# A change to a kernel

A Trainium2 kernel in raw Bass. Each change is traced through the code before it is run; then its result is given, and at the end why.

## The inputs

From the reference program:

~~~python
kernel_name = 'mk_xattn_ffn_d1_seqx_r2_bac3b0'
~~~

The reference program's inputs, by name, type and shape:

~~~text
x: float32 [8, 512, 512]
ctx_1024: float32 [8, 512, 512]
L0_xattn_W_proj: float32 [512, 512]
L0_xattn_b_proj: float32 [512]
L0_ffn_wf: float32 [512, 512]
L0_ffn_uf: float32 [512, 512]
L0_ffn_bf: float32 [512]
L0_ffn_wi: float32 [512, 512]
L0_ffn_ui: float32 [512, 512]
L0_ffn_bi: float32 [512]
L0_ffn_wc: float32 [512, 512]
L0_ffn_uc: float32 [512, 512]
L0_ffn_bc: float32 [512]
L0_ffn_wo: float32 [512, 512]
L0_ffn_uo: float32 [512, 512]
L0_ffn_bo: float32 [512]
L0_ffn_in_c: float32 [512]
~~~

## The kernel

This version passes the check below. Parts that the changes do not touch are left out, as marked.

~~~python
from contextlib import ExitStack
import concourse.bass as bass
from concourse import mybir
F32 = mybir.dt.float32
F32R = mybir.dt.float32r
ALU = mybir.AluOpType
ACT = mybir.ActivationFunctionType
P = 128
HEAD = 32
HPG = P // HEAD
WINDOW = 64
KEYS = P + 2 * WINDOW
EPS = 1e-5
NEG = -3.0e38
DMA = 16
def bass_xattn_ffn(nc, x, x_t, ctx_rows, ctx_t, w_proj, b_proj, w_gates, u_gates, biases, w_out, u_out, b_out, in_c,
                   out, x1_dram, x2_dram, x2t_dram, recip_dram):
    B, T, D = x.shape
    TT = T // P
    G = D // P
    SCALE = float(HEAD) ** -0.5
    NG = 3
    UNITS = NG * G
    TILES = B * TT
    SLOTS = TILES * G
    ALL_UNITS = B * UNITS
    KSTEPS = 2 * G
    KEY0 = [max(P * t - WINDOW, 0) for t in range(TT)]
    SEEN = [min(P * (t + 1) + WINDOW, T) - KEY0[t] for t in range(TT)]
    MASK0 = [WINDOW + KEY0[t] - (P * t - WINDOW) for t in range(TT)]
    MASKW = KEYS + 2 * WINDOW
    HALF_SEES = [[slice(max(P * t + WINDOW * (a - 1), 0) - KEY0[t], min(P * t + WINDOW * (a + 2), T) - KEY0[t])
                  for a in range(2)] for t in range(TT)]
    OWN0 = [P * t - KEY0[t] for t in range(TT)]
    BLK = 32
    SIDES = []
    for t in range(TT):
        blocks = [(0, 0, 0), (0, 1, BLK), (1, 1, BLK)] if t > 0 else []
        if t < TT - 1:
            right = OWN0[t] + P
            blocks += [(2, 2, right), (3, 2, right), (3, 3, right + BLK)]
        SIDES.append(blocks)
    SIDE_Q = [slice(WINDOW if t == 0 else 0, WINDOW if t == TT - 1 else P) for t in range(TT)]
    FIRST_CELL = G * TT + 3
    OWN_BANKS = FIRST_CELL + 1
    WHOLE = OWN_BANKS // G
    SENT = 2 * TT + 1
    FIRST_TWO = G * SENT
    TURNED_X = SENT + 2
    XR = 4
    PAIR = 2
    MOVED = [j for j in range(SENT - 1, TILES) if j % TT < TT - 1]
    def moved(n):
        return sum(j < n for j in MOVED)
    def moves_landed(n):
        return DMA * (P // BLK) * moved(n)
    def by_tensor(n):
        return n - moved(n)
    def split_by(n):
        return max([j + 1 for j in range(n) if j not in MOVED], default=0)
    chunks = [(gt, u, k) for gt in range(NG) for u in (1, 0) for k in range(0, G, PAIR)]
    NCH = len(chunks)
    cell_order = [(u, k) for u in range(2) for k in range(G)]
# ... lines 64 to 71 left out
    PER_SLOT = [len(o) // (TT * G) for o in orders]
    def v_loads(i):
        if G * i >= OWN_BANKS:
            return 1 + (i % TT > 0) + (i % TT < TT - 1)
        return 2
    steps = []
# ... lines 78 to 81 left out
    def cells(n):
        nonlocal cells_done
        for b, j in products[cells_done:cells_done + n]:
            u, _ = orders[b][j]
            steps.append(("cell", (b, j)))
            if j == last_of[b][u]:
                steps.append(("gate", UNITS * b + u))
                gates_due.append((cells_done + products[cells_done:].index((b, j)), ("blend", UNITS * b + u)))
            if b > 0 and j == state_read:
                renewals.extend(("state", G * b + m) for m in range(G - 1))
        cells_done += min(n, len(products) - cells_done)
    def gates(ago=0):
        steps.extend(late)
        late.clear()
        while gates_due and cells_done - gates_due[0][0] > ago:
            _, (kind, unit) = gates_due.pop(0)
            steps.append((kind, unit))
            b, u = unit // UNITS, unit % UNITS
            if u == UNITS - 1 or (b == 0 and u % NG == NG - 1):
                late.append(("state", G * b + u // NG))
    def renew():
        steps.extend(renewals)
        renewals.clear()
    def tile_steps(kind, i):
        if 0 <= i < TILES:
            steps.append((kind, i))
    steps += [("load_x", 0), ("load_k", 0), ("load_x", 1), ("load_v", 0), ("load_x", 2)]
    steps += [("load_k", 1), ("load_v", 1)]
    steps += [("ln1", 0), ("ln1b", 0), ("bias", 0), ("query", 0), ("query_out", 0)]
    steps += [("score", 0), ("ln1", 1), ("score", 1), ("exp", 0), ("recip", 0)]
    SPLIT_AT = {1: [0], 2: [1], G: [2, 3], 2 * G: [4, 5, 6], 3 * G: [7, 8, 9], 4 * G: [10, 11]}
    LOAD_AT = {0: [0, 1, 2], 1: [3], G - 1: [4], G: [5], G + 2: [6], G + 3: [7], 2 * G + 2: [8], 2 * G + 3: [9],
               3 * G: [10], 3 * G + 1: [11]}
    STATE_CHUNKS = [max(c for c in range(NCH) if chunks[c][:2] == (gt, 1)) for gt in range(NG)]
    row_at = {G + 1: 0, 3 * G + 1: 1, 4 * G + 1: 2}
    n = 0
    while cells_done < len(products):
        i, s = n // G, n % G
        if n >= FIRST_TWO:
# ... lines 121 to 126 left out
            if s == 2 and i - 1 in MOVED:
                if i - 2 in MOVED:
                    tile_steps("turn2_lo", i - 2)
                tile_steps("ln2b", i - 1)
            if s == 2 and i - 1 not in MOVED:
                tile_steps("turn2", i - 1)
            gates(2)
            steps.extend(("score", m) for m in ahead[:1])
            if s == 2 and i - 1 not in MOVED:
                tile_steps("turn2_lo", i - 1)
            steps.extend(("score", m) for m in ahead[1:])
# ... lines 138 to 148 left out
            else:
                tile_steps("mult", i)
            gates()
            renew()
            cells(3)
            steps.extend(("recip", m) for m in ahead[:1])
            if s == 0:
                tile_steps("resid", i - 1)
                tile_steps("stat2", i - 1)
            else:
                tile_steps("halves", i)
            steps.extend(("recip", m) for m in ahead[1:])
            if s == 0:
                tile_steps("send", i)
# ... lines 163 to 170 left out
                tile_steps("turn2_hi", i - 2)
            gates()
            cells(7)
            if s == 0 and i - 1 not in MOVED:
                if i - 2 in MOVED:
                    tile_steps("turn2_lo", i - 2)
                tile_steps("ln2b", i - 1)
            if s == 2:
                if i - 2 in MOVED:
                    tile_steps("keep_x2t", i - 2)
                if i + 2 < TILES:
                    steps.append(("norm_rows", i))
                if i - 1 in MOVED:
                    tile_steps("fetch_x2", i - 1)
                tile_steps("bias", i + 2)
            gates(3)
            steps.extend(("sides", m) for m in ahead[1:])
            renew()
            n += 2
            if n == SLOTS + G:
                steps.append(("load_out", 0))
            continue
        steps.extend(("load_w", c) for c in LOAD_AT.get(n, [])[:2])
        if n == 0:
            steps.append(("load_wp", 0))
        steps.extend(("load_w", c) for c in LOAD_AT.get(n, [])[2:])
        early = n <= FIRST_CELL
        if s == 1 and early:
            tile_steps("resid", i - 1)
        if n - 1 in row_at:
            steps.append(("column", row_at[n - 1]))
        if n < SLOTS:
            steps.append(("turn", n))
        if s == 1 and early:
            tile_steps("stat2", i - 1)
            steps.extend(("rest", c) for c in SPLIT_AT.get(n - 1, [])[1:2])
        if s == 3 and early:
            tile_steps("ln1", i + 2)
        if early and n not in row_at:
            steps.append(("exp", n + 1))
        elif not early:
            cells(2)
            if s > 0:
                tile_steps((None, "query", "turn2", "spread")[s], (None, i + 1, i - 1, i)[s])
        if n + 2 < SLOTS:
            steps.append(("score", n + 2))
        if s == 1:
            tile_steps("ln2b", i - 1)
        if s == 3 and i >= WHOLE:
            tile_steps("mult", i)
        if early:
            tile_steps(("proj", "query", "turn2", "spread")[s], (i - 1, i + 1, i - 1, i)[s])
        elif n + 1 < SLOTS:
            steps.append(("exp", n + 1))
        if s == 1:
            tile_steps("query_out", i + 1)
        if n in row_at:
            steps.append(("exp", n + 1))
        if n < SLOTS:
            steps.append(("value", n))
        if n in row_at:
            steps.append(("row", row_at[n]))
        gates()
        if n - 1 in row_at:
            steps.append(("column_sum", row_at[n - 1]))
        if s == 2:
            steps.extend(("rest", c) for c in SPLIT_AT.get(n - 2, [])[2:3])
        if n + 1 < SLOTS:
            steps.append(("recip", n + 1))
            if n + 1 >= OWN_BANKS:
                steps.append(("sides", n + 1))
        if s == 0:
            tile_steps("ln1b", i + 1)
            steps.extend(("rest", c) for c in SPLIT_AT.get(n, [])[0:1])
            tile_steps("bias", i + 1)
            if not early:
                tile_steps("proj", i - 1)
                tile_steps("resid", i - 1)
                tile_steps("stat2", i - 1)
            if i + 2 <= SENT:
                tile_steps("load_k", i + 2)
            tile_steps("load_v", i + 1) if i > 0 else None
        if s == 2:
            tile_steps("load_x", i + 3)
            if not early:
                tile_steps("ln1", i + 2)
        if s == 3 and early:
            tile_steps("mult", i)
        if s == 3 and i >= WHOLE:
            tile_steps("halves", i)
        if n == FIRST_TWO - 1:
            steps += [("exp", n + 2), ("recip", n + 2), ("sides", n + 2)]
            tile_steps("ln1b", i + 2)
            tile_steps("bias", i + 2)
        if FIRST_CELL <= n < FIRST_CELL + 2:
            steps.append(("split_proj", PAIR * (n - FIRST_CELL)))
        steps.extend(("split", c) for c in SPLIT_AT.get(n, []))
        if 0 < n < G:
            steps.extend(("rest", c) for c in SPLIT_AT.get(n, []))
        if n == 0:
            steps.append(("half_bias", 0))
            steps.append(("halve_c0", 0))
        if n >= FIRST_CELL:
            cells(PER_SLOT[min((n - FIRST_CELL) // (TT * G), B - 1)] - 2)
        renew()
        n += 1
        if n == SLOTS + G:
            steps.append(("load_out", 0))
    gates()
    renew()
    gates()
    RING = 8
    items = [(B - 1, 0), (B - 2, 0), (B - 1, 1)] + [("base", t) for t in range(TT)]
    items += [(B - 1, t) for t in range(2, TT)] + [(B - 2, t) for t in range(1, TT)]
    FIRST_BASE = items.index(("base", 0))
    items += [(b, t) for b in range(B - 3, -1, -1) for t in range(TT)]
    emptied = [j for j, it in enumerate(items) if it[0] == "base"] + [j for j, it in enumerate(items) if it[0] != "base"]
# ... lines 288 to 290 left out
    HALF = D // 2
    H_RING = 6
    with ExitStack() as ctx:
        def sb(name, shape, dt):
            return ctx.enter_context(nc.sbuf_tensor(name, shape, dt))
        def pb(name):
            return ctx.enter_context(nc.psum_tensor(name, [P, 512], F32))
        def sem(name):
            return ctx.enter_context(nc.semaphore(name))
        gate_w = sb("gate_w", [P, NG, 2, 2, G, D], F32R)
        state = sb("state", [P, G, T], F32)
        with nc.sbuf_tensor("early_w", [P, 2 * G, D], F32) as early_w:
            raw_w = [early_w[:, k:k + PAIR, :] for k in range(0, 2 * G, PAIR)]
        RAW = len(raw_w)
# ... lines 305 to 319 left out
        probs_t = sb("probs_t", [P, 2 * HPG, P], F32)
        recip = sb("recip", [P, G, P], F32)
        recip_row = recip[:, :, :].rearrange("p g q -> p (g q)")
        attn_hi = sb("attn_hi", [P, G, P], F32R)
        attn_lo = sb("attn_lo", [P, G, P], F32R)
        c0_cols = state_hi[:, 0, 0:P].rearrange("p (k n) -> p k n", n=HEAD)
        gate = sb("gate", [P, 2, T], F32)
        column_t = gate[:, 0, 0:P].rearrange("p (m n) -> p m n", n=HEAD)
        mask = sb("mask", [P, MASKW], F32)
        ident = sb("ident", [P, P], F32)
# ... lines 330 to 334 left out
        MEAN, RSTD = HPG * G, HPG * G + 6
# ... lines 336 to 338 left out
        invsum_t = sb("invsum_t", [P, HEAD], F32)
        bias = sb("bias", [P, NG, G], F32)
        first_bias = sb("first_bias", [P, NG, G], F32)
        c0 = sb("c0", [P, G], F32)
        half = sb("half", [P, 1], F32)
        st1 = sb("st1", [P, 2, 6], F32)
        st2 = sb("st2", [P, 2, 6], F32)
# ... lines 346 to 373 left out
        in_gate = sem("in_gate"); kept = sem("kept"); cell = sem("cell"); c_lo = sem("c_lo")
        bias_half = sem("bias_half"); c0_zero = sem("c0_zero"); c0_lo = sem("c0_lo")
        column_turned = sem("column_turned"); column_sum = sem("column_sum"); biased = sem("biased")
        out_lo = sem("out_lo"); emptied_ps = sem("emptied_ps"); last_summed = sem("last_summed")
        q_ready = sem("q_ready"); expd = sem("expd"); turned_a = sem("turned_a"); recip_out = sem("recip_out")
# ... lines 379 to 410 left out
        def need(eng, s, n):
            if n > 0:
                eng.wait_ge(s, n)
        @block.sync
        def _(sp):
# ... lines 416 to 420 left out
            def load_x1(first, last):
                for o in range(first, last):
                    b, t = outs[o]
                    sp.dma_start(x1_ring[o % X1_RING], x1_rows[TT * b + t]).then_inc(x1_in[o % X1_RING], DMA)
            for kind, i in steps:
# ... lines 426 to 449 left out
                if kind == "load_w":
                    gt, u, k = chunks[i]
                    rows = (u_gates if u else w_gates)[gt][k * P:(k + PAIR) * P, :]
                    need(sp, w_lo, PAIR * (i - RAW + 1))
                    sp.dma_start(raw_w[i % RAW], rows.rearrange("(k p) n -> p k n", p=P)).then_inc(w_in[i], DMA)
# ... lines 455 to 469 left out
                if kind == "send":
# ... lines 471 to 477 left out
                    rows = recip_dram[i, 0:HPG * G, :].rearrange("(h g) q -> h (g q)", h=HPG)
                    sp.dma_start(recip_row, rows.unsqueeze(1).to_broadcast([HPG, HEAD, D])).then_inc(recip_in, DMA)
                if kind == "norm_rows":
                    sp.wait_ge(recip_sent, DMA * (i - SENT + 1))
                    sp.wait_ge(x2_turned, by_tensor(i))
                    need(sp, x2_sent, DMA * moved(i))
                    sp.wait_ge(q_ready, i + 2)
                    for a, row in enumerate((MEAN + 2 * (i % 2), RSTD + i % 2)):
                        sp.dma_start(norm_rows[:, a, :], recip_dram[i, row, :].partition_broadcast(P))                          .then_inc(norm_in, DMA)
                if kind == "load_q":
                    sp.wait_ge(scored, G * i)
# ... lines 489 to 504 left out
                    load_x1(0, 4)
            def reload(b):
                for part in range(2):
                    sp.dma_start(x2t_home[b][:, part].bitcast(F32), x2t_dram[b, :, part]).then_inc(x2t_in[b], DMA)
            for r in range(2):
                sp.wait_ge(x2t_out[r], DMA * TT * (B // 2 - 1))
            sp.wait_ge(gate_sum, ALL_UNITS - 1)
            reload(B - 3)
            sp.wait_ge(out_lo, 2 * G)
            load_x1(4, 8)
            reload(B - 4)
            load_x1(8, X1_RING)
            sp.wait_ge(gate_sum, ALL_UNITS)
            reload(B - 5)
            reload(B - 6)
            for o in range(len(outs)):
                if o >= 1:
                    b, t = outs[o - 1]
                    sp.wait_ge(summed, o)
                    sp.dma_start(out_rows[TT * b + t], h_ring[(o - 1) % H_RING]).then_inc(stored[(o - 1) % H_RING], DMA)
                    load_x1(o - 1 + X1_RING, min(o + X1_RING, len(outs)))
                if o == 2 * TT + 1:
                    sp.wait_ge(out_sum, 3 * TT)
                    reload(1)
                    reload(0)
            last = len(outs) - 1
            b, t = outs[last]
            for c in range(2):
                cols = slice(HALF * c, HALF * (c + 1))
                sp.wait_ge(last_summed, c + 1)
                sp.dma_start(out_rows[TT * b + t][:, cols], h_ring[last % H_RING][:, cols])\
                  .then_inc(stored[last % H_RING], DMA)
            for r in range(H_RING):
                sp.wait_ge(stored[r], DMA * (len(range(r, len(outs), H_RING)) + (r == last % H_RING)))
        @block.gpsimd
        def _(pool):
            pool.memset(ident[:, :], 0.0).then_inc(consts, 1)
            pool.memset(mask[:, :], 0.0).then_inc(consts, 1)
            pool.memset(half[:, :], -0.5).then_inc(consts, 1)
            pool.wait_ge(consts, 3)
            pool.affine_select(out=ident[:, :], in_=ident[:, :], compare_op=ALU.not_equal, fill=1.0,
                               base=0, pattern=[[-1, P]], channel_multiplier=1).then_inc(consts, 1)
            pool.affine_select(out=mask[:, :], in_=mask[:, :], compare_op=ALU.is_ge, fill=NEG,
                               base=-WINDOW, pattern=[[1, MASKW]], channel_multiplier=-1).then_inc(consts, 1)
            pool.wait_ge(consts, 5)
            pool.affine_select(out=mask[:, :], in_=mask[:, :], compare_op=ALU.is_ge, fill=NEG,
                               base=3 * WINDOW, pattern=[[-1, MASKW]], channel_multiplier=1).then_inc(consts, 1)
            for kind, i in steps:
                if kind == "ln1":
                    pool.wait_ge(var1, i + 1)
                    pool.tensor_tensor(rs1[:, i % 2:i % 2 + 1], ve1[:, i % 2:i % 2 + 1], half[:, :], ALU.pow)\
                        .then_inc(rstd1, 1)
                if kind == "bias":
                    if i < TURNED_X:
                        pool.wait_ge(ln1, i + 1)
                    else:
                        pool.wait_ge(stat1, i + 1)
                    if i == 0:
                        pool.wait_ge(bp_in, DMA)
                    pool.tensor_tensor(xr[:, i % XR, :], xr[:, i % XR, :], bp_row[:, :], ALU.add).then_inc(xr_ready, 1)
                if kind == "rest":
                    gt, u, k0 = chunks[i]
                    for k in range(k0, k0 + PAIR):
                        pool.wait_ge(w_hi, PAIR * i + k - k0 + 1)
                        pool.tensor_tensor(gate_w[:, gt, u, 1, k, :], raw_w[i % RAW][:, k - k0, :],
                                           gate_w[:, gt, u, 0, k, :].bitcast(F32), ALU.subtract).then_inc(w_lo, 1)
                if kind == "split_proj":
                    for k in range(i, i + PAIR):
                        pool.wait_ge(wp_hi, k + 1)
                        pool.tensor_tensor(proj_w[:, 1, k, :], wp[:, k, :], proj_w[:, 0, k, :].bitcast(F32),
                                           ALU.subtract).then_inc(wp_lo, 1)
                if kind == "halves":
                    pool.wait_ge(attn_round, i - WHOLE + 1)
                    need(pool, projected, i)
                    pool.tensor_tensor(attn_lo[:, :, :], attn if i < SENT else recip[:, :, :], attn_hi[:, :, :].bitcast(F32), ALU.subtract)\
                        .then_inc(attn_split, 1)
                if kind == "recip" and i < G * SENT:
                    pool.wait_ge(inverted, i + 1)
                    need(pool, spread, i // G)
                    pool.tensor_copy(recip[:, i % G, :].rearrange("p (h d) -> p h d", h=HPG),
                                     inv_rows[:, :, i % G].unsqueeze(2).to_broadcast([P, HPG, HEAD]))\
                        .then_inc(inv, 1)
                if kind == "stat2":
                    pool.wait_ge(var2, i + 1)
                    pool.tensor_tensor(rs2[:, i % 2:i % 2 + 1], ve2[:, i % 2:i % 2 + 1], half[:, :], ALU.pow)\
                        .then_inc(rstd2, 1)
            for o in range(len(outs) - 1):
                pool.wait_ge(tanhed, o + 1)
                pool.wait_ge(x1_in[o % X1_RING], DMA * (o // X1_RING + 1))
                row = h_ring[o % H_RING]
                pool.tensor_tensor(row, row, x1_ring[o % X1_RING], ALU.add).then_inc(summed, 1)
        @block.tensor
        def _(pe):
            def product(ps, lhs, rhs, start, stop):
                pe.matmul(ps, lhs[0], rhs[0], start=start, stop=False)
                pe.matmul(ps, lhs[0], rhs[1], start=False, stop=False)
                return pe.matmul(ps, lhs[1], rhs[0], start=False, stop=stop)
            def keep_busy(times):
                for _ in range(times):
                    pe.transpose(ps_v[:, 0:P], ident[:, :], ident[:, :])
            pe.wait_ge(consts, 4)
            keep_busy(16)
            for kind, i in steps:
# ... lines 608 to 663 left out
                if kind == "value":
# ... lines 665 to 690 left out
                    mm.then_inc(valued, 1)
                if kind == "row":
                    pe.wait_ge(c0_lo, 1)
                    pe.wait_ge(w_lo, PAIR * (STATE_CHUNKS[i] + 1))
# ... lines 695 to 700 left out
                if kind == "spread":
# ... lines 702 to 704 left out
                    for g in range(G):
                        mm = pe.transpose(ps_m[:, g * P:(g + 1) * P], recip[:, g, :], ident[:, :])
                    mm.then_inc(spread, 1)
                if kind == "proj":
# ... lines 709 to 723 left out
                    mm.then_inc(projected, 1)
                if kind == "turn2" and i not in MOVED:
                    pe.wait_ge(x2_done, i + 1)
                    need(pe, q_ready, min(i + 3, TURNED_X))
                    need(pe, column_turned, len([n for n in row_at if n < G * (i + 1) + 2]))
                    for k in range(G):
                        mm = pe.transpose(ps_m[:, k * P:(k + 1) * P], x2[:, k * P:(k + 1) * P], ident[:, :])
                    mm.then_inc(x2_turned, 1)
                if kind == "cell":
                    b, j = i
                    u, part = orders[b][j]
                    m, gt, k = u // NG, u % NG, part % G
                    if j == 0:
                        pe.wait_ge(w_lo, PAIR * NCH)
# ... lines 738 to 746 left out
                    else:
                        moving = (state_hi[:, k, :], state_lo[:, k, :])
                    w = gate_w[:, gt, part // G, :, k, m * P:(m + 1) * P]
                    mm = product(ps_g[u % 2][:, :], (w[:, 0, :], w[:, 1, :]), moving, j == first_of[b][u], j == last_of[b][u])
                    if j == last_of[b][u]:
# ... lines 752 to 787 left out
        def _(act):
            act.dma_start(c0[:, :], in_c).then_inc(c_in, DMA)
            act.dma_start(bp_row[:, :], b_proj.partition_broadcast(P)).then_inc(bp_in, DMA)
            for gt in range(NG):
                act.dma_start(bias[:, gt, :], biases[gt]).then_inc(const_in, DMA)
            for kind, i in steps:
                if kind == "query_out":
# ... lines 795 to 801 left out
                    act.activation(c0_cols[:, :, 0], c0[:, :], ACT.Copy).then_inc(c0_hi, 1)
                if kind == "exp":
                    need(act, inverted, i - 2 * G + 1)
                    for h in range(HPG):
                        act.wait_ge(masked, HPG * i + h + 1)
                        row = probs[:, i % 2, h, 0:SEEN[i // G % TT]]
                        act.activation(row, row, ACT.Exp, bias=rowmin[:, i % 2, h:h + 1], scale=-1.0,
                                       accum_out=rowsum[:, i // G % 2, i % G, h:h + 1]).then_inc(expd, 1)
                if kind == "turn":
                    act.wait_ge(turned, i + 1)
                    need(act, valued, i - i % 2 if i >= FIRST_TWO else i)
                    act.activation(own_home[i], ps_turn[i][:, :].rearrange("p (a q) -> p a q", a=HPG), ACT.Copy)\
                       .then_inc(turned_a, 1)
                if kind == "spread":
                    act.wait_ge(spread, i + 1)
                    act.activation(attn, ps_m[:, :].rearrange("p (g q) -> p g q", g=G), ACT.Copy).then_inc(recip_out, 1)
                if kind == "halves":
                    act.wait_ge(attn_t, i + 1)
                    need(act, projected, i)
                    act.activation(attn_hi[:, :, :], attn if i < SENT else recip[:, :, :], ACT.Copy).then_inc(attn_round, 1)
                if kind == "split_proj":
                    if i == 0:
                        act.wait_ge(wp_in, DMA)
                    for k in range(i, i + PAIR):
                        act.activation(proj_w[:, 0, k, :], wp[:, k, :], ACT.Copy).then_inc(wp_hi, 1)
                if kind == "turn2_hi":
                    b, t = i // TT, i % TT
                    act.wait_ge(x2_blocks, moved(i + 1))
                    act.activation(x2t[b % 2][:, 0, :, t * P:(t + 1) * P], x2[:, :].rearrange("p (k q) -> p k q", k=G),
                                   ACT.Copy).then_inc(x2_hi, 1)
                if kind == "turn2" and i not in MOVED:
                    b, t = i // TT, i % TT
                    act.wait_ge(x2_turned, by_tensor(i + 1))
                    if t == 0 and b >= 2:
                        act.wait_ge(gate_sum, UNITS * (b - 1))
                        act.wait_ge(x2t_out[b % 2], DMA * TT * (b // 2))
                    act.activation(x2t[b % 2][:, 0, :, t * P:(t + 1) * P], ps_m[:, :].rearrange("p (k q) -> p k q", k=G),
                                   ACT.Copy).then_inc(x2_hi, 1)
                if kind == "split":
                    gt, u, k0 = chunks[i]
                    act.wait_ge(w_in[i], DMA)
                    for k in range(k0, k0 + PAIR):
                        act.activation(gate_w[:, gt, u, 0, k, :], raw_w[i % RAW][:, k - k0, :], ACT.Copy)\
                           .then_inc(w_hi, 1)
                if kind == "gate":
                    b, m, gt = i // UNITS, i % UNITS // NG, i % NG
                    act.wait_ge(gate_sum, i + 1)
                    if b == 0:
                        act.wait_ge(biased, gt + 1)
                    if gt == 2:
                        act.wait_ge(in_gate, G * b + m + 1)
                    else:
                        need(act, cell, G * b + m)
                    act.activation(gate[:, min(gt, 1), :], ps_g[i % 2][:, :], ACT.Tanh,
                                   bias=(first_bias if b == 0 else bias)[:, gt, m:m + 1],
                                   scale=1.0 if gt == 0 else 0.5).then_inc(gated, 1)
                    if i == ALL_UNITS - 3:
                        act.wait_ge(raw_in, 2 * DMA)
                        for k in range(2 * G):
                            hi, raw = (wo_hi, raw_wo) if k < G else (uo_hi, raw_uo)
                            act.activation(hi[:, k % G, :], raw[:, k % G, :], ACT.Copy).then_inc(out_hi, 1)
                if kind == "state":
                    b, m = i // G, i % G
                    need(act, state_used, b)
                    act.wait_ge(cell, i + 1)
                    act.activation(state_hi[:, m, :], state[:, m, :], ACT.Copy, scale=0.5).then_inc(c_hi, 1)
            for o in range(len(outs) - 1):
                row = h_ring[o % H_RING]
                act.wait_ge(emptied_ps, TT + o + 1)
                act.activation(row, row, ACT.Tanh).then_inc(tanhed, 1)
            o = len(outs) - 1
            for c in range(2):
                row = h_ring[o % H_RING][:, HALF * c:HALF * (c + 1)]
                act.wait_ge(emptied_ps, TT + o + c + 1)
                act.activation(row, row, ACT.Tanh).then_inc(tanhed, 1)
        @block.vector
        def _(dve):
            dve.memset(invsum[:, :], 0.0).then_inc(padded, 1)
            for h in range(HPG):
                dve.memset(ps_a[h][:, :], 0.0).then_inc(banks_zero, 1)
            dve.wait_ge(consts, 6)
            for kind, i in steps:
                if kind == "ln1":
                    r = i % 2
                    dve.wait_ge(x_in[i % XR], DMA * (i // XR + 1))
                    dve.bn_stats(st1[:, r, :], xr[:, i % XR, :]).then_inc(stat1, 1)
                    dve.wait_ge(stat1, i + 1)
                    dve.bn_aggr(mv1[:, r, :], st1[:, r, :]).then_inc(aggr1, 1)
                    dve.wait_ge(aggr1, i + 1)
                    need(dve, rstd1, i - 1)
                    dve.tensor_scalar(ve1[:, r:r + 1], mv1[:, r, 1:2], EPS, None, ALU.add).then_inc(var1, 1)
                if kind == "ln1b":
                    r = i % 2
                    dve.wait_ge(rstd1, i + 1)
                    need(dve, q_turned, i)
                    if i > SENT:
                        dve.wait_ge(x2_turned, by_tensor(i - 2))
# ... lines 899 to 902 left out
                    dve.tensor_scalar(xn[:, :], xr[:, i % XR, :], mv1[:, r, 0:1], rs1[:, r:r + 1],
                                      ALU.subtract, ALU.mult).then_inc(ln1, 1)
                if kind == "query_norm":
                    mean, rstd = [norm_rows[:, a, :].unsqueeze(1).to_broadcast([P, G, P]) for a in range(2)]
                    dve.wait_ge(xt_in, DMA * (i - TURNED_X + 1))
                    dve.wait_ge(norm_in, 2 * DMA * (i - TURNED_X + 1))
                    dve.tensor_tensor(queries[:, :, :], queries[:, :, :], mean, ALU.subtract).then_inc(centred, 1)
                    dve.wait_ge(centred, i - TURNED_X + 1)
                    dve.tensor_tensor(queries[:, :, :], queries[:, :, :], rstd, ALU.mult).then_inc(q_ready, 1)
                if kind == "score":
                    t = i // G % TT
# ... lines 914 to 917 left out
                    for h in range(HPG):
                        dve.tensor_tensor_reduce(probs[:, i % 2, h, 0:SEEN[t]],
                                                 ps_a[h][:, score_at[i]:score_at[i] + SEEN[t]],
                                                 mask[:, MASK0[t]:MASK0[t] + SEEN[t]], -SCALE, -NEG, ALU.add, ALU.min,
                                                 rowmin[:, i % 2, h:h + 1]).then_inc(masked, 1)
                if kind == "recip":
                    r, g = i // G % 2, i % G
                    dve.wait_ge(expd, HPG * (i + 1))
# ... lines 926 to 941 left out
                if kind == "sides":
# ... lines 943 to 954 left out
                    turn.then_inc(turned_b, 1)
                if kind == "mult":
                    dve.wait_ge(valued, G * (i + 1))
                    if i < SENT:
                        dve.wait_ge(recip_out, i + 1)
                        dve.tensor_tensor(tile_row[:, :], ps_v[:, :], tile_row[:, :], ALU.mult).then_inc(attn_t, 1)
                    else:
                        dve.wait_ge(recip_in, DMA * (i - SENT + 1))
                        dve.tensor_tensor(recip_row, ps_v[:, :], recip_row, ALU.mult).then_inc(attn_t, 1)
                if kind == "resid":
                    row = xr[:, i % XR, :]
                    dve.wait_ge(projected, i + 1)
                    dve.wait_ge(xr_ready, i + 1)
                    dve.tensor_tensor(row, ps_m[:, :], row, ALU.add).then_inc(x1_done, 1)
                if kind == "stat2":
                    r = i % 2
                    row = xr[:, i % XR, :]
                    dve.wait_ge(x1_done, i + 1)
                    dve.bn_stats(st2[:, r, :], row).then_inc(stat2, 1)
                    dve.wait_ge(stat2, i + 1)
                    dve.bn_aggr(mv2[:, r, :], st2[:, r, :]).then_inc(aggr2, 1)
                    dve.wait_ge(aggr2, i + 1)
                    need(dve, rstd2, i - 1)
                    dve.tensor_scalar(ve2[:, r:r + 1], mv2[:, r, 1:2], EPS, None, ALU.add).then_inc(var2, 1)
                if kind == "ln2b":
                    r = i % 2
                    dve.wait_ge(rstd2, i + 1)
                    dve.wait_ge(q_turned, min(i + 3, TURNED_X))
                    need(dve, x2_turned, by_tensor(i))
                    if i + 2 >= TURNED_X:
                        dve.wait_ge(q_ready, min(i + 3, TILES))
                    if i - 1 in MOVED:
                        dve.wait_ge(x2_lo, i)
                    dve.tensor_scalar(x2[:, :], xr[:, i % XR, :], mv2[:, r, 0:1], rs2[:, r:r + 1],
                                      ALU.subtract, ALU.mult).then_inc(x2_done, 1)
                if kind == "turn2" and i in MOVED:
                    b, t = i // TT, i % TT
                    dve.wait_ge(x2_moved, moves_landed(i + 1))
                    dve.wait_ge(q_ready, min(i + 4, TILES))
                    dve.transpose(x2[:, :].rearrange("p (k q) -> p k q", k=G),
                                  x2t[b % 2][:, 1, :, t * P:(t + 1) * P].bitcast(F32)).then_inc(x2_blocks, 1)
                if kind == ("turn2_lo" if isinstance(i, int) and i + 1 >= SENT else "turn2"):
                    b, t = i // TT, i % TT
                    cols = slice(t * P, (t + 1) * P)
                    dve.wait_ge(x2_hi, i + 1)
                    if i in MOVED:
                        dve.tensor_tensor(x2t[b % 2][:, 1, :, cols], x2[:, :].rearrange("p (k q) -> p k q", k=G),
                                          x2t[b % 2][:, 0, :, cols].bitcast(F32), ALU.subtract).then_inc(x2_lo, 1)
                        continue
                    dve.tensor_tensor(x2t[b % 2][:, 1, :, cols], ps_m[:, :].rearrange("p (k q) -> p k q", k=G),
                                      x2t[b % 2][:, 0, :, cols].bitcast(F32), ALU.subtract).then_inc(x2_lo, 1)
                if kind == "halve_c0":
                    dve.memset(c0_cols[:, :, :].bitcast(F32), 0.0).then_inc(c0_zero, 1)
                    dve.wait_ge(c0_hi, 1)
                    dve.tensor_tensor(c0_cols[:, :, 1], c0[:, :], c0_cols[:, :, 0].bitcast(F32), ALU.subtract)\
                       .then_inc(c0_lo, 1)
                if kind == "column":
                    dve.wait_ge(row_done, i + 1)
                    need(dve, biased, i)
                    for a in range(0, P, BLK):
                        row_part = ps_m[0:BLK, :].rearrange("p (m j) -> p m j", j=P)[:, :, a:a + BLK]
                        turn = dve.transpose(column_t[a:a + BLK, :, :], row_part)
                    turn.then_inc(column_turned, 1)
                if kind == "column_sum":
                    dve.wait_ge(column_turned, i + 1)
                    dve.wait_ge(bias_half, 1)
                    scale = 0.5 if i else 1.0
                    dve.scalar_tensor_tensor(out=first_bias[:, i, :], in0=column_t[:, :, 0], scalar=scale,
                                             in1=bias[:, i, :], op0=ALU.mult, op1=ALU.add).then_inc(column_sum, 1)
                    dve.wait_ge(column_sum, i + 1)
                    dve.scalar_tensor_tensor(out=first_bias[:, i, :], in0=column_t[:, :, 1], scalar=scale,
                                             in1=first_bias[:, i, :], op0=ALU.mult, op1=ALU.add).then_inc(biased, 1)
                if kind == "half_bias":
                    dve.wait_ge(const_in, DMA * NG)
                    dve.tensor_scalar(bias[:, 1:NG, :], bias[:, 1:NG, :], 0.5, None, ALU.mult).then_inc(bias_half, 1)
                if kind == "blend":
                    b, m, gt = i // UNITS, i % UNITS // NG, i % NG
                    if gt == 1:
                        dve.wait_ge(gated, i + 1)
                        dve.scalar_tensor_tensor(out=gate[:, 0, :], in0=gate[:, 1, :], scalar=1.0, in1=gate[:, 0, :],
                                                 op0=ALU.add, op1=ALU.mult).then_inc(in_gate, 1)
                    if gt == 2 and b == 0:
                        dve.wait_ge(c_in, DMA)
                        dve.wait_ge(gated, i + 1)
                        dve.tensor_scalar(gate[:, 1, :], gate[:, 1, :], 1.0, c0[:, m:m + 1], ALU.add, ALU.mult)\
                           .then_inc(kept, 1)
                        dve.wait_ge(kept, m + 1)
                        if m == 0:
                            dve.wait_ge(wp_lo, G)
                            dve.wait_ge(projected, WHOLE)
                        dve.tensor_tensor(state[:, m, :], gate[:, 1, :], gate[:, 0, :], ALU.add).then_inc(cell, 1)
                    if gt == 2 and b > 0:
                        dve.wait_ge(gated, i + 1)
                        dve.scalar_tensor_tensor(out=gate[:, 1, :], in0=gate[:, 1, :], scalar=1.0, in1=state[:, m, :],
                                                 op0=ALU.add, op1=ALU.mult).then_inc(kept, 1)
                        dve.wait_ge(kept, G * b + m + 1)
                        dve.scalar_tensor_tensor(out=state[:, m, :], in0=gate[:, 1, :], scalar=0.5, in1=gate[:, 0, :],
                                                 op0=ALU.mult, op1=ALU.add).then_inc(cell, 1)
                    if i == ALL_UNITS - 2:
                        for k in range(2 * G):
                            lo, hi, raw = (wo_lo, wo_hi, raw_wo) if k < G else (uo_lo, uo_hi, raw_uo)
                            dve.wait_ge(out_hi, k + 1)
                            dve.tensor_tensor(lo[:, k % G, :], raw[:, k % G, :], hi[:, k % G, :].bitcast(F32),
                                              ALU.subtract).then_inc(out_lo, 1)
                if kind == "state":
                    m = i % G
                    dve.wait_ge(c_hi, i + 1)
                    dve.scalar_tensor_tensor(out=state_lo[:, m, :], in0=state[:, m, :], scalar=0.5,
                                             in1=state_hi[:, m, :].bitcast(F32), op0=ALU.mult, op1=ALU.subtract)\
                       .then_inc(c_lo, 1)
            dve.wait_ge(bo_in, DMA)
            dve.wait_ge(c_lo, G * B)
            for r, j in enumerate(emptied[:-1]):
                b, t = items[j]
                ps = ps_ring[j % RING]
                dve.wait_ge(out_sum, j + 1)
                if b == "base":
                    dve.tensor_tensor(base[:, t, :], ps[:, :], bp_row[:, :], ALU.add).then_inc(emptied_ps, 1)
                else:
                    o = r - TT
                    if o == 0:
                        dve.wait_ge(emptied_ps, TT)
                    need(dve, stored[o % H_RING], DMA * (o // H_RING))
                    dve.tensor_tensor(h_ring[o % H_RING], ps[:, :], base[:, t, :], ALU.add).then_inc(emptied_ps, 1)
            o = len(outs) - 1
            b, t = outs[o]
            row, x1_row = h_ring[o % H_RING], x1_ring[o % X1_RING]
            need(dve, stored[o % H_RING], DMA * (o // H_RING))
            for c in range(2):
                n = slice(HALF * c, HALF * (c + 1))
                dve.wait_ge(out_sum, emptied[-1] + c + 1)
                dve.tensor_tensor(row[:, n], ps_ring[(emptied[-1] + c) % RING][:, n], base[:, t, n], ALU.add)\
                   .then_inc(emptied_ps, 1)
            dve.wait_ge(x1_in[o % X1_RING], DMA * (o // X1_RING + 1))
            for c in range(2):
                n = slice(HALF * c, HALF * (c + 1))
                dve.wait_ge(tanhed, o + c + 1)
                dve.tensor_tensor(row[:, n], row[:, n], x1_row[:, n], ALU.add).then_inc(last_summed, 1)
def kernel(x, ctx_1024, L0_xattn_W_proj, L0_xattn_b_proj, L0_ffn_wf, L0_ffn_uf, L0_ffn_bf, L0_ffn_wi,
           L0_ffn_ui, L0_ffn_bi, L0_ffn_wc, L0_ffn_uc, L0_ffn_bc, L0_ffn_wo, L0_ffn_uo, L0_ffn_bo, L0_ffn_in_c):
# ... lines 1095 to 1097 left out
    def transposed(a):
        return np.ascontiguousarray(np.swapaxes(np.asarray(a), -1, -2))
    def columns(a):
        return np.ascontiguousarray(np.asarray(a).reshape(-1, P).T)
# ... lines 1102 to 1112 left out
    d = {n: nc.dram_tensor(n, a.shape, mybir.dt.from_np(a.dtype), kind="ExternalInput").ap()
         for n, a in arrays.items()}
    out = nc.dram_tensor("out", arrays["x"].shape, F32, kind="ExternalOutput").ap()
    x1_dram = nc.dram_tensor("x1_dram", arrays["x"].shape, F32, kind="Internal").ap()
    B, T, D = arrays["x"].shape
    x2_dram = nc.dram_tensor("x2_dram", (B * T // P, P, D), F32, kind="Internal").ap()
    recip_dram = nc.dram_tensor("recip_dram", (B * T // P, HEAD, P), F32, kind="Internal").ap()
    x2t_dram = nc.dram_tensor("x2t_dram", (B, P, 2, D // P, T), F32, kind="Internal").ap()
# ... lines 1121 to 1127 left out
~~~

## The check

Each version is built for the chip and then run in the instruction-level simulator with its race detector on. The run must end, and the outputs must be finite and agree with the reference within bounds. A version can fail by a data race, a semaphore race, a deadlock, NaN or inf, wrong values, a read of memory that it has not written, or a refusal by the build. The simulator fills memory that was never written with NaN and refuses most reads of bytes that still belong to an earlier tile.

## Change 1, to the kernel above

~~~diff
--- before.py
+++ after.py
@@ -216,6 +216,9 @@
             steps.append(("score", n + 2))
         if s == 1:
             tile_steps("ln2b", i - 1)
+        recip_first = early and s == 2
+        if recip_first:
+            steps.append(("recip", n + 1))
         if s == 3 and i >= WHOLE:
             tile_steps("mult", i)
         if early:
@@ -236,7 +239,8 @@
         if s == 2:
             steps.extend(("rest", c) for c in SPLIT_AT.get(n - 2, [])[2:3])
         if n + 1 < SLOTS:
-            steps.append(("recip", n + 1))
+            if not recip_first:
+                steps.append(("recip", n + 1))
             if n + 1 >= OWN_BANKS:
                 steps.append(("sides", n + 1))
         if s == 0:
@@ -550,6 +554,18 @@
             pool.affine_select(out=mask[:, :], in_=mask[:, :], compare_op=ALU.is_ge, fill=NEG,
                                base=3 * WINDOW, pattern=[[-1, MASKW]], channel_multiplier=1).then_inc(consts, 1)
             for kind, i in steps:
+                if kind == "column_sum":
+                    pool.wait_ge(column_turned, i + 1)
+                    pool.wait_ge(bias_half, 1)
+                    row = first_bias[:, i, :]
+                    pool.tensor_tensor(row, column_t[:, :, 0], column_t[:, :, 1], ALU.add).then_inc(column_sum, 1)
+                    pool.wait_ge(column_sum, (1, 2, 4)[i])
+                    if i > 0:
+                        pool.tensor_tensor(row, row, half[:, :].to_broadcast([P, G]), ALU.mult).then_inc(column_sum, 1)
+                        pool.wait_ge(column_sum, (1, 3, 5)[i])
+                        pool.tensor_tensor(row, bias[:, i, :], row, ALU.subtract).then_inc(biased, 1)
+                    else:
+                        pool.tensor_tensor(row, row, bias[:, i, :], ALU.add).then_inc(biased, 1)
                 if kind == "ln1":
                     pool.wait_ge(var1, i + 1)
                     pool.tensor_tensor(rs1[:, i % 2:i % 2 + 1], ve1[:, i % 2:i % 2 + 1], half[:, :], ALU.pow)\
@@ -847,7 +863,7 @@
                     b, m, gt = i // UNITS, i % UNITS // NG, i % NG
                     act.wait_ge(gate_sum, i + 1)
                     if b == 0:
-                        act.wait_ge(biased, gt + 1)
+                        act.wait_ge(biased, NG)
                     if gt == 2:
                         act.wait_ge(in_gate, G * b + m + 1)
                     else:
@@ -1015,15 +1031,6 @@
                         row_part = ps_m[0:BLK, :].rearrange("p (m j) -> p m j", j=P)[:, :, a:a + BLK]
                         turn = dve.transpose(column_t[a:a + BLK, :, :], row_part)
                     turn.then_inc(column_turned, 1)
-                if kind == "column_sum":
-                    dve.wait_ge(column_turned, i + 1)
-                    dve.wait_ge(bias_half, 1)
-                    scale = 0.5 if i else 1.0
-                    dve.scalar_tensor_tensor(out=first_bias[:, i, :], in0=column_t[:, :, 0], scalar=scale,
-                                             in1=bias[:, i, :], op0=ALU.mult, op1=ALU.add).then_inc(column_sum, 1)
-                    dve.wait_ge(column_sum, i + 1)
-                    dve.scalar_tensor_tensor(out=first_bias[:, i, :], in0=column_t[:, :, 1], scalar=scale,
-                                             in1=first_bias[:, i, :], op0=ALU.mult, op1=ALU.add).then_inc(biased, 1)
                 if kind == "half_bias":
                     dve.wait_ge(const_in, DMA * NG)
                     dve.tensor_scalar(bias[:, 1:NG, :], bias[:, 1:NG, :], 0.5, None, ALU.mult).then_inc(bias_half, 1)
~~~

### Trace

1. The diff, hunk by hunk.
- Hunk 1: for `early and s == 2`, `("recip", n + 1)` is emitted after `score`/`ln2b` and before `turn2` and `value`.
- Hunk 2: the old `recip` emission is skipped for those n.
- Hunk 3: Pool gains `column_sum`: three or two `tensor_tensor` on `first_bias`, `column_t` (inside `gate[:, 0, 0:P]`), `bias`, `half`; semaphores `column_turned`, `bias_half`, `column_sum`, `biased`.
- Hunk 4: ACT `gate` for b == 0 waits `biased` at NG instead of gt + 1.
- Hunk 5: DVE loses its `column_sum`, with its waits on `column_turned`, `bias_half`, `column_sum` and its increments.

2. Sizes. `ps` tensors are [P, 512], and the row `ps_v[:, :]` is multiplied into a D-wide row, so D = 512 and G = 4. `ps_g` takes T columns and T = 512 fits the code, so TT = 4. Then FIRST_CELL = 19, OWN_BANKS = 20, SENT = 9 and FIRST_TWO = 36. `row_at` = {5: 0, 13: 1, 17: 2}. Columns and column sums fall at n = 6, 14, 18.

3. Hunk 1 fires at n = 2, 6, 10, 14, 18. Is `exp(n + 1)` still before `recip(n + 1)`? It is emitted late only when `n in row_at` or when not early. The row slots 5, 13, 17 all have s = 1, and n = 18 is early. So for every moved slot the line `if early and n not in row_at: steps.append(("exp", n + 1))` has already run. At n = 18 the partner `sides` needs n + 1 >= 20, while n + 1 = 19, so no `sides` step changes relation. Each recip is emitted exactly once.

4. Can the earlier recip block DVE? At n = 6, DVE does `dve.wait_ge(expd, HPG * (i + 1))` = 32 for i = 7. ACT `exp(7)` waits `masked` 29 to 32, from DVE `score(7)` emitted at n = 5, and `inverted` >= 0. ACT `turn(6)`, ahead of it, waits `turned` 7 and `valued` 6, both from PE steps no later than `turn(6)`. None needs `turn2(0)`, `value(6)` or `column_sum(0)`, the steps now behind recip. The rest of DVE's recip body (lines 926 to 941) is left out and cannot be checked; no printed line in the jumped region feeds it.

5. Pool's recip copy: `pool.wait_ge(inverted, i + 1)` and `need(pool, spread, i // G)`. For i = 7 the second is spread >= 1, from `spread(0)` at n = 3; for i = 19 it is 4, from `spread(3)` at n = 15. At n = 10 and n = 14 it now precedes `rest` of chunks 6 and 9. Does its producer need those chunks? ACT's `exp(11)` sits behind `split` 4, 5, 6, which wait `w_in`. Load 6 needs `w_lo` >= 2*(6-4+1) = 6, that is chunks 0 to 2, done by n = 4. For `exp(15)`, split 9 needs load 9, `w_lo` >= 12, chunks 0 to 5, rested by n = 9. No cycle.

6. Pool `column_sum` counts. i = 0: one increment, total 1; both waits are covered by `pool.wait_ge(column_sum, (1, 2, 4)[i])` = 1, then the add increments `biased` to 1. i = 1: add brings 2, wait 2; multiply brings 3, wait 3; subtract brings `biased` 2. i = 2: add brings 4, wait 4; multiply brings 5, wait 5; `biased` 3. Every total equals its wait, and the removed DVE block was the only other printed incrementer, so one engine owns both semaphores. The self-waits also cover the Pool read-after-write caution in the Trainium skill's "GPSIMD Engine Reference".

7. Arithmetic. `pool.memset(half[:, :], -0.5)` gives the constant. For i > 0 the row is -0.5*(c0 + c1), and `bias - row` is bias + 0.5*(c0 + c1), with bias already halved: the old result. For i = 0 it is c0 + c1 + bias, scale 1.0. Operand order in the subtract is bias first, as needed. Rounding differs only in the last bits.

8. Legality. `column_t[:, :, 0]` is [P, 4] from the "(k or m) 32" split of 128 columns, `first_bias[:, i, :]` and `bias[:, i, :]` are [P, 4], and `half` broadcasts [P, 1] to [P, 4] with a step-0 read. All are F32 in SBUF. Pool may not touch PSUM, and no operand is there: `column_t` is in `gate`, an `sb` tensor. `half` was written before Pool's `consts` wait of 3.

9. Are all four transposes visible to Pool when only the last one increments? `turn.then_inc(column_turned, 1)` is attached to the a = 96 transpose; the first three carry nothing. Formerly the reader was DVE itself. The Trainium skill's "PSUM — Partial Sum Buffer" page states VectorE's queue is strict FIFO and that an engine-attached update fires on completion, so the fourth completion follows the three before it. All 128 partitions of `column_t` are written when Pool passes `column_turned` >= i + 1.

10. Can DVE overwrite `column_t` under Pool's read? At n = 14 `column(1)` does `need(dve, biased, i)`, 1. `biased` 1 follows the first add, which read `column_t`, because the final add waited for it. At n = 18 the wait is 2. Closed for all three rounds.

11. Can ACT's tanh overwrite `column_t`? Gate 0 writes `gate[:, 0, :]`. With Pool as reader, a wait of gt + 1 = 1 would leave column sums 1 and 2 uncovered, but the line now reads `act.wait_ge(biased, NG)`, so it waits for 3, after Pool's last read. DVE's blend writes the same bytes only after `gated`, hence later still.

12. `bias` itself: DVE waits `const_in`, halves groups 1 and 2, increments `bias_half`; Pool waits `bias_half` 1, which also covers group 0's DMA. ACT's later reads for b > 0 inherit this through `biased`. The removed DVE waits therefore leave no reader uncovered.

13. Deadlock from Pool now waiting on the column chain. `column_sum(0)` at n = 6 needs DVE `column(0)`, PE `row(0)` at n = 5, and `w_lo` >= PAIR*(1+1) = 4: chunks 0, 1, rested at n = 1, 2. `column_sum(1)` needs `w_lo` 12: chunks 0 to 5, rested by n = 9. `column_sum(2)` needs `w_lo` 20: chunks 0 to 9, with chunk 9 rested at n = 14, after `column_sum(1)` but before `column_sum(2)`. `column_sum(1)` itself never needs chunk 9. Correction of scope: `column(1)` also needs `biased` 1, Pool's own earlier work at n = 6. No loop.

14. Does ACT's stronger wait close a loop? The first cells are emitted at n = 19, so the first gate is after `column_sum(2)` at n = 18 in every engine's list. Pool reaches that sum through `recip(19)`, whose DVE and ACT producers precede any gate. PE `turn2(0)` at n = 6 waits `column_turned` 1, set by `column(0)` at the head of n = 6 on DVE, ahead of the moved `recip(7)`. PE `turn2(2)` at n = 14 waits 2, likewise set earlier. PE `row` lines 695 to 700 are left out; the printed ones are met.

15. Weighing. No fault is found in printed lines. The riskiest new access is Pool's read of `column_t` inside `gate`, now across engines; it is closed by `need(dve, biased, i)` against DVE and `act.wait_ge(biased, NG)` against ACT. The remaining doubt is DVE's unseen recip body under the new order. The version is expected to pass.

Verdict before the run: it passes the check (chance of passing: 88 in 100).

### Result

The version passed the check. It also gave the right result on a Trainium2 chip.

## Why change 1 passed

A near version failed with a data race:

~~~text
RaceCondition: Single-core race (core 0)
WRITE(gate) without proper synchronization with prior op READ(gate) which is Pool instruction #77, but this WRITE is only synchronized with Pool instructions through #76.
Prior Instruction I-1188 :  PL TensorTensor wait:S[bias_half]>=1 out=[dt.float32@first_bias_set+8:[[12, 128], [1, 4]]] in=[dt.float32@gate_set:[[1024, 128], [32, 4]], dt.float32@gate_set+1:[[1024, 128], [32, 4]]] op=AluOpType.add  update:S[column_sum]++1
[cut]
~~~

From that version to this one:

~~~diff
--- before.py
+++ after.py
@@ -864,5 +864,5 @@
                     act.wait_ge(gate_sum, i + 1)
                     if b == 0:
-                        act.wait_ge(biased, gt + 1)
+                        act.wait_ge(biased, NG)
                     if gt == 2:
                         act.wait_ge(in_gate, G * b + m + 1)
~~~

The easiest break was the overlap of `column_t` with `gate[:, 0, 0:P]`, now that Pool reads it in `column_sum`. ACT's first `gt == 0` tanh overwrites those bytes. `act.wait_ge(biased, NG)` keeps it right: Pool's third `biased` increment follows its wait for `column_sum` 4, which means the add for i = 2 has completed.

The near version differs only in `act.wait_ge(biased, gt + 1)`. For gt = 0 that is met at 1, after i = 0 only. Its message names the unprotected read: Pool #77, output `first_bias_set+8`, which is i = 2 (2 × 4), inputs `gate_set` and `gate_set+1` with step 32. The write is ordered only through #76, likely the `recip(19)` copy that stands just before `column_sum(2)` in Pool's list. The message does not name the writer; likely it is ACT's first tanh into `gate[:, 0, :]`.

Before the change DVE did this read. ACT's later waits on DVE semaphores, such as `masked`, likely covered it there; the exact step of the first gate rests on left-out lines.

DVE's own overwrite through `column(1)` and `column(2)` is held by `need(dve, biased, i)`. The deciding rule, that the wait before the overwrite must cover the last read, comes from the code and the message.

The trace in hindsight. Step 11 decided it, naming the fault that the near run later showed. It says too much in one point: it has the weaker wait leave column sums 1 and 2 uncovered, but the message shows the write ordered through Pool #76, which is after the reads for i = 1, so only the read for i = 2 was exposed.
Step 6 is false in "both waits are covered": for i = 0 only one `column_sum` wait runs, at 1, since the second stands under `if i > 0`. Its totals 1, 3, 5 hold.
Step 9 is an inference: the skill page gives strict FIFO and increments on completion.
Steps 4 and 14 rest partly on left-out lines (DVE's `recip` body, PE's `row`). The pass settles for the checker those doubts and the order of the four transposes; the right result on the chip shows no harm in that run.

To carry over. When a read of a buffer that shares bytes with another moves to a different engine, check that every later writer of those bytes is ordered, by its own wait or through other waits, after the last read before it, not only after the first one it needs for its own data.
